# A change to a kernel

A Trainium2 kernel in Tile. Each change is traced through the code before it is run; then its result is given, and at the end why.

## The inputs

From the reference program:

~~~python
kernel_name = 'mk_xattn_ffn_d1_seqx_r4_61b588'
~~~

The reference program's inputs, by name, type and shape:

~~~text
x: float32 [4, 1024, 256]
ctx_1024: float32 [4, 77, 256]
fside_Bx16_0: float32 [4, 16]
L0_xattn_ln1_w: float32 [256]
L0_xattn_ln1_b: float32 [256]
L0_xattn_ln2_w: float32 [256]
L0_xattn_ln2_b: float32 [256]
L0_xattn_Wq: float32 [256, 1024]
L0_xattn_Wkv: float32 [256, 2048]
L0_xattn_Wout: float32 [1024, 256]
L0_ffn_Wr: float32 [256, 9]
L0_ffn_Wg: float32 [9, 256, 704]
L0_ffn_Wu: float32 [9, 256, 704]
L0_ffn_Wd: float32 [9, 704, 256]
~~~

## The kernel

This version passes the check below. Parts that the changes do not touch are left out, as marked.

~~~python
from contextlib import ExitStack
import concourse.bass as bass
import concourse.tile as tile
from concourse import mybir
from concourse.masks import make_identity
from concourse._compat import with_exitstack
F32 = mybir.dt.float32
I32 = mybir.dt.int32
U32 = mybir.dt.uint32
AF = mybir.ActivationFunctionType
ALU = mybir.AluOpType
AX = mybir.AxisListType
P = 128
EPS = 1e-5
NOWHERE = 1 << 20
@with_exitstack
def kernel_body(
    ctx: ExitStack,
    tc: tile.TileContext,
    x: bass.AP,
    ctx_in: bass.AP,
    fside: bass.AP,
# ... lines 23 to 34 left out
):
    nc = tc.nc
    B, N, D = x.shape
    J = ctx_in.shape[1]
    H = fside.shape[1]
    INNER = wq.shape[1]
    DH = INNER // H
    E, _, FF = wg.shape
    C = D // P
    NP = H // 2
    TOK = B * N
    TB = 512
    NS = TB // P
    NG = TOK // TB
    GPB = N // TB
    NF = FF // P
    FT = FF - NF * P
    HJ = H * J
    JA = 64
    JR = J - JA
    NR = 2
    HR = H // NR
    KC = NP + NR
    W = 16
    N2 = NP // 2
    NA = KC * P
    KT = KC + C
    Q = 32
    NQ = P // Q
    N_SUB = NG * NS
    LAG = 3
    DE = D + E
    HB = TB // J
    banks = [(h, min(HB, H - h)) for h in range(0, H, HB)]
    assert banks[-1][1] * J + E <= TB
    assert N2 == 4
    assert FT == 64 and DH == 64 and C == 2 and JR <= W and H * W == NR * P and B * W == JA
    ATT_SCALE = DH**-0.5
    V = P // 4
    QMAX = (2 * TOK + E * (V - 1)) // V
    QMIN = 2 * TOK // V
    NPAIR, EARLY, QUADS, ONES, FLEX, QUART = 26, 6, 6, 7, 5, 2
    PAIRS = NPAIR - EARLY - 2 * QUADS
    PARTS = {"early": 1, "quad": 1, "quad2": 1, "pair": 1, "one": 1, "flex": 2, "quart": 4}
    assert QMAX == 8 * NPAIR + 4 * (ONES + FLEX + QUART)
    assert QMIN - 7 * E > 8 * (NPAIR - 2) and QMIN - 8 * (NPAIR - 1) > 6 * E
    assert NPAIR - EARLY - E > 2 * (QUADS - 1)
    assert QMIN - 8 * NPAIR - 3 * E > 4 * (ONES - 2) and 2 * FLEX >= E + 1 and 4 * QUART >= E - 1
    LP = TOK + 3 * P
    WORDS = 4
    ROWS = E * LP + (ONES + 1) * P
    assert ROWS % P == 0 and LP % 2 == 0
    G_EARLY = NG - 4
    assert E * (2 * P - 1) + 2 * P * (EARLY - 1) < 2 * G_EARLY * TB
    x_v = x.flatten_outer_dims().rearrange("(g p s) d -> g p s d", p=P, s=NS)
    out_r = out.flatten_outer_dims()
    out_v = out_r.rearrange("(g p s) d -> g p s d", p=P, s=NS)
    ctx.enter_context(tc.manual_schedule())
    const = ctx.enter_context(tc.tile_pool(name="const", bufs=1))
    dram = ctx.enter_context(tc.tile_pool(name="dram", bufs=1, space=bass.MemoryType.DRAM))
    y_d = dram.tile([TOK, D], F32, name="y_d")
    u_d = dram.tile([P, NP * DE], F32, name="u_d")
    a_d = [dram.tile([P, KT * P], F32, name=f"a_d{i}") for i in range(2)]
    list_d = dram.tile([ROWS, WORDS], I32, name="list_d")
    ident = const.tile([P, P], F32, name="ident")
    make_identity(nc, ident)
    eps_t = const.tile([P, 1], F32, name="eps_t")
    nc.vector.memset(eps_t, EPS)
    ones = const.tile([P, P], F32, name="ones")
    nc.vector.memset(ones, 1.0)
    seen = const.tile([P, E], F32, name="seen")
    nc.vector.memset(seen, 0.0)
    tab = ctx.enter_context(tc.tile_pool(name="tab", bufs=1))
    ps_mm = ctx.enter_context(tc.tile_pool(name="ps_mm", bufs=5, space=bass.MemoryType.PSUM))
    ps_sc = ctx.enter_context(tc.tile_pool(name="ps_sc", bufs=1, space=bass.MemoryType.PSUM))
    assert len(banks) == 3
    stat = ctx.enter_context(tc.tile_pool(name="stat", bufs=4))
    halves = [ExitStack() for _ in range(2)]
    ctx.enter_context(halves[1])
    attention = ctx.enter_context(ExitStack())
    BH = B // 2
    def strips(out, left, right, **kw):
        for a in range(0, P, Q):
            nc.tensor.matmul(out[a : a + Q], left(a), right, **kw)
    def mm_tile(name):
        return ps_mm.tile([P, TB], F32, tag="mm", name=name)
    turn_of = [0]
    def bank_tile(name):
        turn_of[0] = (turn_of[0] + 1) % 8
        if turn_of[0] < 5:
            return mm_tile(name)
        k = turn_of[0] - 5
        return ps_sc.tile([P, TB], F32, tag=f"sc{k}", name=name)
    def evict(k, dst, src):
        if k % 2:
            nc.vector.tensor_copy(dst, src)
        else:
            nc.scalar.copy(dst, src)
    g_half, u_half = {}, {}
    for i in (1, 0):
        apool = halves[i].enter_context(tc.tile_pool(name=f"apool{i}", bufs=1))
        g_half[i] = apool.tile([P, BH, C, HJ + E], F32, name=f"g{i}")
        u_half[i] = apool.tile([P, BH, KC, DE], F32, name=f"u{i}")
    g_sb = [g_half[b // BH][:, b % BH] for b in range(B)]
    u_sb = [u_half[b // BH][:, b % BH] for b in range(B)]
    WARM = 6
    idle = u_half[0][:, 0, 0, :D]
    nc.vector.memset(idle, 0.0)
    def warm(ks):
        for k in ks:
            nc.tensor.matmul(
                bank_tile(f"warm{k}")[:, :D], idle[:, :P], idle, start=True, stop=True
            )
    warm(range(2 * WARM // 3))
    rank = const.tile([P, NS, E], F32, name="rank")
    base = const.tile([P, NS, E], F32, name="base")
# ... lines 151 to 153 left out
    def moments(src, n, name):
        k = src.shape[1]
        st = stat.tile([P, k, 6], F32, tag="bn", name=f"bn_{name}")
        mv = stat.tile([P, k, 2], F32, tag="mv", name=f"mv_{name}")
        for i in range(k):
            nc.vector.bn_stats(st[:n, i, :], src[:n, i, :])
        for i in range(k):
            nc.vector.bn_aggr(mv[:n, i, :], st[:n, i, :])
        return mv
    pools = {}
    zs, an_of, lines = [], [], []
    def open_attention():
        for name, bufs in (("qpool", 2), ("rpool", 2)):
            pools[name] = attention.enter_context(tc.tile_pool(name=name, bufs=bufs, side="right"))
        q = pools["qpool"]
        zs.extend(q.tile([P, D], F32, name=f"z{i}", bufs=1) for i in range(2))
        an_of.append(q.tile([P, KT * P], F32, name="an", bufs=1))
        for z in zs + [an_of[0][:, NA:]]:
            nc.gpsimd.memset(z[:, D - 1 : D], 1.0)
        for i in range(3):
            lines.append(
                [q.tile([P, NS, WORDS], F32, name=f"line{i}_{k}", bufs=1) for k in range(2)]
            )
            for t in lines[-1]:
                nc.gpsimd.memset(t.bitcast(I32), NOWHERE)
        for an in an_of:
            nc.gpsimd.memset(an[:, H * JA : NA], 0.0)
    xg = {}
    pools["xpool"] = attention.enter_context(tc.tile_pool(name="xpool", bufs=4, side="right"))
    def load_x(g):
        xg[g] = pools["xpool"].tile([P, NS, D], F32, tag="x", name=f"x{g}")
        nc.sync.dma_start(out=xg[g], in_=x_v[g])
    zscale, zstats = {}, {}
    def query_stats(g, s):
        if g not in zstats:
            zstats[g] = stat.tile([P, NS, 6], F32, tag="bnq", name=f"bn_q{g}", bufs=2)
        return nc.vector.bn_stats(zstats[g][:, s, :], xg[g][:, s, :])
    def query_variance(g):
        st = zstats.pop(g)
        mv = stat.tile([P, NS, 2], F32, tag="mvq", name=f"mv_q{g}", bufs=3)
        for s in range(NS):
            nc.vector.bn_aggr(mv[:, s, :], st[:, s, :])
        var = stat.tile([P, NS], F32, tag="qvar", name=f"qvar{g}")
        nc.vector.tensor_scalar(var, mv[:, :, 1], 1.0 + EPS, EPS * EPS, ALU.mult, ALU.add)
        zscale[g] = [mv, var]
    def query_root(g):
        sd = stat.tile([P, NS], F32, tag="qsd", name=f"qsd{g}")
        nc.scalar.activation(sd, zscale[g][1], AF.Sqrt)
        zscale[g].append(sd)
    def off_mean(name, g, mv, r):
        o = stat.tile([P, NS], F32, tag=name, name=f"{name}{g}")
        nc.vector.scalar_tensor_tensor(o, mv[:, :, 0], -1.0, r, ALU.mult, ALU.mult)
        return o
    def query_scale(g):
        mv, _, sd = zscale[g]
        r = stat.tile([P, NS], F32, tag="qr", name=f"qr{g}")
        nc.vector.reciprocal(r, sd)
        zscale[g] = (off_mean("qo", g, mv, r), r, sd)
    zTs, exs, sms, lgs, aTs, nmx, fstats, pscs = {}, {}, {}, {}, {}, {}, {}, {}
    def query(i):
        g, s = divmod(i, NS)
        o, r, _ = zscale[g]
        z = zs[i % 2] if i < LAG else an_of[0][:, NA:]
        nc.scalar.activation(
            z[:, : D - 1], xg[g][:, s, : D - 1], AF.Identity,
            bias=o[:, s : s + 1], scale=r[:, s : s + 1],
        )
    def query_turn(i):
        z = zs[i % 2]
        pz = mm_tile(f"pz{i}")
        for c in range(C):
            nc.tensor.transpose(pz[:, c * P : (c + 1) * P], z[:, c * P : (c + 1) * P], ident)
        zT = zTs[i] = pools["qpool"].tile([P, C, P], F32, tag="zT", name=f"zT{i}")
        nc.scalar.copy(zT.rearrange("p c t -> p (c t)"), pz[:, : C * P])
    def turned_query(i, c):
        if i < LAG:
            return lambda a: zTs[i][:, c, a : a + Q]
        return lambda a: aTs[i - LAG][:, a // Q, KC + c, :]
    def scores(i, k):
        h, n = banks[k]
        if k == 0:
            nmx[i] = stat.tile([P, H], F32, tag="mx", name=f"mx{i}")
        psc = pscs[k] = ps_sc.tile([P, TB], F32, tag=f"sc{k}", name=f"psc{i}_{k}")
        w = n * J + (E if h + n == H else 0)
        for c in range(C):
            strips(
                psc[:, :w], turned_query(i, c), g_sb[i // NS // GPB][:, c, h * J : h * J + w],
                start=(c == 0), stop=(c == C - 1),
            )
        nc.vector.tensor_reduce(
            nmx[i][:, h : h + n], psc[:, : n * J].rearrange("p (h j) -> p h j", h=n), AX.X,
            ALU.max, negate=True,
        )
    def exponentials(i, k):
        h, n = banks[k]
        if k == 0:
            exs[i] = pools["qpool"].tile([P, H, J], F32, tag="ex", name=f"ex{i}")
            sms[i] = stat.tile([P, H], F32, tag="sm", name=f"sm{i}")
        for q in range(n):
            nc.scalar.activation(
                exs[i][:, h + q, :], pscs[k][:, q * J : (q + 1) * J], AF.Exp,
                bias=nmx[i][:, h + q : h + q + 1], accum_out=sms[i][:, h + q : h + q + 1],
            )
    def queries_logits(i):
        g, s = divmod(i, NS)
        if s == 0:
            lgs[g] = pools["rpool"].tile([P, NS, E], F32, tag="lg", name=f"lg{g}")
        n = banks[-1][1] * J
        nc.scalar.activation(
            lgs[g][:, s, :], pscs[len(banks) - 1][:, n : n + E], AF.Copy,
            scale=zscale[g][2][:, s : s + 1],
        )
    def attention_weights(i):
        ex, sm = exs.pop(i), sms.pop(i)
        rs = stat.tile([P, H], F32, tag="rs", name=f"rs{i}")
        nc.vector.reciprocal(rs, sm)
        an = an_of[0]
        nc.vector.tensor_tensor(
            an[:, : H * JA].rearrange("p (h j) -> p h j", h=H), ex[:, :, 0:JA],
            rs.unsqueeze(2).to_broadcast([P, H, JA]), ALU.mult,
        )
        four = H // N2
        nc.vector.tensor_tensor(
            an[:, H * JA : NA].rearrange("p (m w n) -> p n m w", w=W, n=N2)[:, :, :, :JR],
            ex[:, :, JA:J].rearrange("p (n m) j -> p n m j", n=N2),
            rs.rearrange("p (n m) -> p n m", n=N2).unsqueeze(3).to_broadcast([P, N2, four, JR]),
            ALU.mult,
        )
    def weights_turn(i):
        turned = pools["qpool"].tile([P, NQ, KT, Q], F32, tag="anT", name=f"anT{i}", bufs=1)
        nc.vector.transpose(turned, an_of[0].rearrange("p (k q t) -> p q k t", q=NQ, t=Q))
        nc.sync.dma_start(out=a_d[i % 2], in_=turned.rearrange("p q k t -> p (q k t)"))
    def weights_back(i):
        aT = aTs[i] = pools["qpool"].tile([P, NQ, KT, Q], F32, tag="aT", name=f"aT{i}")
        there = a_d[i % 2]
        by_key = there.rearrange("(a i) (q m) -> q i a m", i=Q, q=NQ)
        for q in range(NQ):
            nc.sync.dma_start(
                out=aT[q * Q : (q + 1) * Q].rearrange("i a k t -> i a (k t)"), in_=by_key[q]
            )
    pos = {}
    def values(i):
        b = i // NS // GPB
        aT = aTs.pop(i)
        po = pos[i] = mm_tile(f"po{i}")
        for n in range(KC):
            strips(
                po[:, :DE], lambda a: aT[:, a // Q, n, :], u_sb[b][:, n, :],
                start=(n == 0), stop=(n == KC - 1),
            )
    def attended(i):
        g, s = divmod(i, NS)
        po = pos.pop(i)
        nc.vector.tensor_tensor(xg[g][:, s, :], po[:, :D], xg[g][:, s, :], ALU.add)
        nc.vector.tensor_tensor(lgs[g][:, s, :], po[:, D:DE], lgs[g][:, s, :], ALU.add)
    def residual_stats(i):
        g, s = divmod(i, NS)
        if s == 0:
            fstats[g] = stat.tile([P, NS, 6], F32, tag="bnf", name=f"bn_f{g}", bufs=2)
        nc.vector.bn_stats(fstats[g][:, s, :], xg[g][:, s, :])
    vsides = ExitStack()
    vside = vsides.enter_context(tc.tile_pool(name="vside", bufs=1))
    with ExitStack() as kvs:
        kside = kvs.enter_context(tc.tile_pool(name="kside", bufs=1))
        crows = kside.tile([2, D], F32, name="crows")
        frows = kside.tile([2, B, NP], F32, name="frows")
# ... lines 320 to 322 left out
        junk = const.tile([P, 1], F32, name="junk")
        nc.scalar.activation(junk, eps_t, AF.Sqrt)
        wrow = kside.tile([P, D], F32, name="wrow")
        wq_sb = kside.tile([P, C, INNER], F32, name="wq_sb")
        wk_sb = kside.tile([P, C, INNER], F32, name="wk_sb")
        QT = 4
        brow = vside.tile([P, NP // QT, B * J], F32, name="brow")
        wv_sb = vside.tile([P, C, INNER], F32, name="wv_sb")
        wo_sb = vside.tile([P, NP, DE], F32, name="wo_sb")
        assert B == NS
        cx, cn = (pools["xpool"].tile([P, B, D], F32, tag="x", name=n) for n in ("cx", "cn"))
# ... lines 334 to 347 left out
        nrow = kside.tile([1, D], F32, name="nrow")
        nc.gpsimd.dma_start(out=nrow, in_=ln2_w.rearrange("(o d) -> o d", o=1))
        qb = kside.tile([P, C, P // QT], F32, name="qb")
        nc.gpsimd.memset(qb, 0.0)
        nc.gpsimd.dma_start(out=qb[:, :, 0], in_=ln2_b.rearrange("(c p) -> p c", p=P))
        wr_sb = vside.tile([P, C, E], F32, name="wr_sb")
        wr_last = vside.tile([P, E], F32, name="wr_last")
        nc.gpsimd.dma_start(out=wr_sb, in_=wr.rearrange("(c p) e -> p c e", p=P))
        nc.gpsimd.dma_start(out=wr_last, in_=wr[D - 1 : D, :].to_broadcast([P, E]))
        cst = kside.tile([P, B, 6], F32, name="cst")
        cmv = kside.tile([P, B, 2], F32, name="cmv")
# ... lines 359 to 362 left out
        csd = kside.tile([P, B], F32, name="csd")
        cr = kside.tile([P, B], F32, name="cr")
        cm = kside.tile([P, B], F32, name="cm")
        nc.scalar.activation(csd[:J], cmv[:J, :, 1], AF.Sqrt, bias=eps_t[:J])
        wqT = kside.tile([P, NP, D], F32, name="wqT")
        cT = vside.tile([P, C, B * J], F32, name="cT")
        cwb = kside.tile([P, C, 2], F32, name="cwb")
        warm(range(2 * WARM // 3, WARM))
        two = kside.tile([2, 2, P // 2], F32, name="two")
        nc.vector.tensor_copy(two, ident[:2, :2].unsqueeze(2).to_broadcast([2, 2, P // 2]))
        def turn_queries(k):
            pt = bank_tile(f"pwq{k}")
            for n in range(2):
                for c in range(C):
                    nc.tensor.transpose(
                        pt[:, n * D + c * P : n * D + (c + 1) * P],
                        wq_sb[:, c, (2 * k + n) * P : (2 * k + n + 1) * P], ident,
                    )
            return pt
        wlast = kside.tile([P, NP], F32, name="wlast")
        def scale_queries(k, pt):
            two = slice(2 * k, 2 * k + 2)
            nc.vector.tensor_tensor(
                wqT[:, two, :], pt.rearrange("p (n d) -> p n d", n=2),
                wrow.unsqueeze(1).to_broadcast([P, 2, D]), ALU.mult,
            )
            nc.vector.tensor_scalar(wlast[:, two], wqT[:, two, D - 1], -1.0, None, ALU.mult)
        def take_last(k):
            for n in (2 * k, 2 * k + 1):
                nc.scalar.activation(
                    wqT[:, n, :], wqT[:, n, :], AF.Identity, bias=wlast[:, n : n + 1]
                )
# ... lines 395 to 432 left out
        shift = kside.tile([P, NP, B], F32, name="shift")
        scale1 = kside.tile([P, NP, B], F32, name="scale1")
        def rows_to_all():
            pfs, pw = bank_tile("pfs"), bank_tile("pw")
            nc.tensor.matmul(
                pfs[:, : B * NP], two.rearrange("r t p -> r (t p)"),
                frows.rearrange("r b n -> r (b n)"), start=True, stop=True,
            )
            nc.tensor.matmul(pw[:, :D], ones[:1, :], nrow, start=True, stop=True)
            nc.scalar.copy(wrow, pw[:, :D])
            heads = pfs[:, : B * NP].rearrange("p (b n) -> p n b", b=B)
            nc.vector.tensor_scalar(scale1, heads, ATT_SCALE, ATT_SCALE, ALU.mult, ALU.add)
            nc.vector.tensor_scalar(shift, heads, ATT_SCALE, None, ALU.mult)
        warm(range(WARM, WARM + 1))
        cfold_all = kside.tile([P, NP, P // QT], F32, name="cfold")
        nc.vector.memset(cfold_all, 0.0)
        cfold = cfold_all[:, :, : 2 * B].rearrange("p n (t b) -> p n t b", t=2)
        def place_of(n, t):
            k, q = divmod(n, N2)
            return (2 * q + t) * 2 + k
        crow = kside.tile([P, D], F32, name="crow")
        cq = kside.tile([P, NP], F32, name="cq")
        def small_offsets():
            pcq = bank_tile("pcq")
            for c in range(C):
                for q in range(QT):
                    nc.tensor.matmul(
                        pcq[q * P // QT : (q + 1) * P // QT, :D], qb[:, c, :],
                        wq_sb[:, c, q * quarter : (q + 1) * quarter],
                        start=(c == 0), stop=(c == C - 1),
                    )
            return pcq
        TURN = NP - NP // 2
        kT = kside.tile([P, NP, B * J], F32, name="kT")
        kTs = kside.tile([P, NP, B * J], F32, name="kTs")
# ... lines 468 to 499 left out
        def turn_offsets():
            pt = bank_tile("pcqt")
            for k in range(2):
                nc.tensor.transpose(
                    pt[:, k * P : (k + 1) * P], crow[:, k * P : (k + 1) * P], ident
                )
            return pt
        def take_offsets(pt):
            nc.vector.tensor_copy(
                cq.rearrange("p (q k) -> p q k", k=2),
                pt[:, : 2 * P].rearrange("p (k q r) -> p q k r", k=2, q=QT)[:, :, :, 0],
            )
        def fold_offsets():
            for t in range(2):
                half = slice(64 * t, 64 * t + 64)
                nc.vector.tensor_tensor(
                    cfold[half, :, t, :], scale1[half],
                    cq[half].unsqueeze(2).to_broadcast([64, NP, B]), ALU.mult,
                )
                nc.vector.tensor_tensor(
                    cfold[half, :, t, :], cfold[half, :, t, :], shift[half], ALU.add
                )
        wz = vside.tile([P, C, E], F32, name="wz")
        WC = 32
        wc_all = vside.tile([P, C, WC], F32, name="wc")
        nc.vector.memset(wc_all, 0.0)
        wc = wc_all[:, :, :E]
        mean = vside.tile([P, E], F32, name="mean")
        def router_mean():
            pm = bank_tile("pm")
            for c in range(C):
                nc.tensor.matmul(
                    pm[:, :E], ones, wr_sb[:, c, :], start=(c == 0), stop=(c == C - 1)
                )
            return pm
        def router_weights(pm):
            nc.vector.tensor_tensor(
                wz, wr_sb, wr_last.unsqueeze(1).to_broadcast([P, C, E]), ALU.subtract
            )
            nc.vector.tensor_scalar(mean, pm[:, :E], 1.0 / D, None, ALU.mult)
            nc.vector.tensor_tensor(
                wc, wr_sb, mean.unsqueeze(1).to_broadcast([P, C, E]), ALU.subtract
            )
        vals = vside.tile([P, NP, B, JA], F32, name="vals")
        vrem = vside.tile([P, NP, B, W], F32, name="vrem")
        urem = vside.tile([P, NP, DE], F32, name="urem")
        first = nc.gpsimd.memset(vrem, 0.0)
        tc.add_manual_dep(
# ... lines 548 to 551 left out
        before = const.tile([P, P], F32, name="before")
# ... lines 553 to 556 left out
        tok_i = const.tile([P, NS], I32, name="tok_i")
        nc.gpsimd.iota(tok_i, pattern=[[1, NS]], base=0, channel_multiplier=NS)
        def wide_iota(name, pattern, shape):
            i = vside.tile(shape, I32, name=f"{name}_i")
            nc.gpsimd.iota(i, pattern=pattern, base=0, channel_multiplier=0)
            return i, tab.tile(shape, F32, name=name)
        MOST = max(EARLY, QUADS, PAIRS, ONES, 2 * FLEX, 4 * QUART)
        num_i, num = wide_iota("num", [[1, MOST], [0, E]], [P, MOST, E])
        lane_i = tab.tile([P, 1], I32, name="lane_i")
        nc.gpsimd.iota(lane_i, pattern=[[0, 1]], base=0, channel_multiplier=1)
        lane, lane2, lane4, thirds = (
            tab.tile([P, 1], F32, name=n) for n in ("lane", "lane2", "lane4", "thirds")
        )
        past_lane = tab.tile([P, 5], F32, name="past_lane")
        lanes_of = {1: lane, 2: lane2, 4: lane4}
        part = {n: tab.tile([P, n], F32, name=f"part{n}") for n in (2, 4)}
# ... lines 573 to 585 left out
        PAD = 8
        sums = {}
        for name in ("early", "first", "quad", "pair", "one", "flex", "quart"):
            sums[name] = [tab.tile([P, PAD + E], F32, name=f"{name}_sum{k}") for k in range(5)]
            for t in sums[name]:
                nc.gpsimd.memset(t[:, :PAD], 0.0)
        fill = kside.tile([P, ROWS * WORDS // P], I32, name="fill")
# ... lines 593 to 628 left out
        def offset_rows(b, queues):
            nc.vector.tensor_copy(g_sb[b][:, :, HJ:], wz)
            for t in range(2):
                for k in range(NP // QT):
                    queues[t].dma_start(
                        out=g_sb[b][P - 1 : P, C - 1, :HJ].rearrange(
                            "p (q t k j) -> p q t k j", q=QT, t=2, j=J
                        )[:, :, t, k, :],
                        in_=brow.rearrange("(q r) k m -> q r k m", q=QT)[
                            :, t * B + b, k, b * J : (b + 1) * J
                        ],
                    )
        offset_rows(0, (nc.sync, nc.gpsimd))
        wopool = kvs.enter_context(tc.tile_pool(name="wopool", bufs=1))
        woT = wopool.tile([P, C, INNER], F32, name="woT")
        wl = wopool.tile([P, INNER // 4], F32, name="wl")
        def turn_wo(k, c):
            pt = bank_tile(f"pwo{k}_{c}")
            for q in range(TB // P):
                nc.tensor.transpose(
                    pt[:, q * P : (q + 1) * P], wo_sb[:, k + q, c * P : (c + 1) * P], ident
                )
            evict(c, woT[:, c, k * P : k * P + TB], pt)
        def wo_logits():
            pl = mm_tile("pwl")
            for c in range(C):
                for i in range(4):
                    nc.tensor.matmul(
                        pl[i * WC : (i + 1) * WC, :quarter], wc_all[:, c, :],
                        woT[:, c, i * quarter : (i + 1) * quarter],
                        start=(c == 0), stop=(c == C - 1),
                    )
            nc.vector.tensor_copy(wl, pl[:, :quarter])
        def turn_logits():
            pt = mm_tile("pwlt")
            for q in range(2):
                nc.tensor.transpose(
                    pt[:, q * P : (q + 1) * P], wl[:, q * P : (q + 1) * P], ident
                )
            nc.vector.tensor_copy(
                wo_sb[:, :, D:].rearrange("p (i q) e -> p i q e", i=4),
                pt[:, : 2 * P].rearrange("p (q i e) -> p i q e", q=2, i=4)[:, :, :, :E],
            )
        def context_values(k, new=mm_tile):
            n = k // 2 + k % 2 * N2
            pv = new(f"pv{n}")
            for c in range(C):
                w, kw = wv_sb[:, c, n * P : (n + 1) * P], dict(start=(c == 0), stop=(c == C - 1))
                if k < 2:
                    nc.tensor.matmul(pv[:, : B * J], w, cT[:, c, :], **kw)
                else:
                    strips(pv[:, : B * J], lambda a: w[:, a : a + Q], cT[:, c, :], **kw)
            src = pv[:, : B * J].rearrange("p (b j) -> p b j", b=B)
            evict(k, vals[:, n], src[:, :, 0:JA])
            evict(k, vrem[:, n, :, :JR], src[:, :, JA:J])
        def quarters_of(n, name, left, new):
            pus = [new(f"{name}_{t}") for t in range(2)]
            for k in range(2):
                for t, pu in enumerate(pus):
                    half = slice(64 * t, 64 * t + 64)
                    nc.tensor.matmul(
                        pu[64 * k : 64 * k + 64, :DE], left(n + k * N2)[half],
                        wo_sb[half, n + k * N2, :], start=True, stop=True,
                    )
            return pus
        def first_keys(b, n, new):
            pus = quarters_of(n, f"pu{b}_{n}", lambda m: vals[:, m, b, :], new)
            for t, pu in enumerate(pus):
                evict(t, u_sb[b][:, 2 * n + t, :], pu[:, :DE])
        def other_keys(n):
            pus = quarters_of(
                n, f"pur{n}", lambda m: vrem[:, m].rearrange("p b w -> p (b w)"), mm_tile
            )
            for t, pu in enumerate(pus):
                evict(t, urem[:, 2 * n + t, :], pu[:, :DE])
        def other_keys_there():
            nc.sync.dma_start(out=u_d, in_=urem.rearrange("p n d -> p (n d)"))
        def other_keys_placed(b):
            rows = u_d.rearrange("(k b w) (n m) -> k b (w n) m", b=B, w=W, n=N2)
            for k in range(2):
                nc.sync.dma_start(
                    out=u_sb[b][64 * k : 64 * k + 64, NP:, :],
                    in_=rows[k, b].rearrange("p (t d) -> p t d", t=2),
                )
        def fill(*what, new=mm_tile):
            for b, n in what:
                first_keys(b, n, new)
        def first_scores(k):
            scores(0, k)
            exponentials(0, k)
# ... lines 719 to 748 left out
    def rest_of_keys(*ns, last=False):
        for n in ns:
            other_keys(n)
        if last:
            other_keys_there()
# ... lines 754 to 762 left out
    END = max(left)[0]
    left[END, 2] = numbers
    def extra(i, k):
        left.get((i, k), lambda: None)()
    sent = []
    def after(i, others, reason):
        for other in others:
            tc.add_manual_dep(
                i.ins, other.ins.name,
                mybir.DependencyInfo(mybir.DependencyClass.Sync, mybir.DependencyReason.DATA),
                reason=reason,
            )
    PRODUCT = "product"
    wide = [P, NS, E]
    routed = {}
    def small(g, name, shape=(P, NS), dt=F32, **kw):
        return pools["rpool"].tile(list(shape), dt, tag=f"r_{name}", name=f"r_{name}{g}", **kw)
    def over(t):
        return t.unsqueeze(2).to_broadcast(wide)
    later = []
    def residual(g):
        def kept():
            nc.sync.dma_start(out=out_v[g], in_=xg[g])
        if g == NG - 2:
            later.append(kept)
        else:
            kept()
        mv = stat.tile([P, NS, 2], F32, tag="mvf", name=f"mv_f{g}", bufs=2)
        st = fstats.pop(g)
        for s in range(NS):
            yield nc.vector.bn_aggr(mv[:, s, :], st[:, s, :])
        routed[g] = dict(mv=mv)
    def root(g):
        sd = routed[g]["sd"] = small(g, "sd")
        nc.scalar.activation(sd, routed[g]["mv"][:, :, 1], AF.Sqrt, bias=eps_t)
    def logits(g):
        v = nc.vector
        r = routed[g]["r"] = small(g, "r")
        yield v.reciprocal(r, routed[g]["sd"])
        lg = lgs.pop(g)
        yield v.tensor_tensor(lg, lg, over(r), ALU.mult)
        mx, pb = small(g, "mx"), small(g, "pb", wide)
        routed[g]["pb"] = pb
        yield v.tensor_reduce(mx, lg, AX.X, ALU.max)
        yield v.tensor_tensor(pb, lg, over(mx), ALU.subtract)
    def exponential(g):
        nc.scalar.activation(routed[g]["pb"], routed[g]["pb"], AF.Exp)
    def normalised(g):
        y = pools["rpool"].tile([P, NS, D], F32, tag="y", name=f"y{g}", bufs=1)
        r = routed[g]["r"]
        o = off_mean("fo", g, routed[g]["mv"], r)
        for s in range(NS):
            yield nc.scalar.activation(
                y[:, s, :], xg[g][:, s, :], AF.Identity,
                bias=o[:, s : s + 1], scale=r[:, s : s + 1],
            )
        nc.sync.dma_start(out=y_d.rearrange("(g p s) d -> g p s d", p=P, s=NS)[g], in_=y)
    def choices(g):
# ... lines 821 to 846 left out
        tg = small(g, "tg", (P, NS), I32)
        nc.gpsimd.tensor_scalar(tg, tok_i, g * TB, None, ALU.add)
        entries = []
        for k in range(2):
            entry = lines[g % 3][k]
            entries.append(entry)
            nc.gpsimd.tensor_copy(
                entry.bitcast(I32)[:, :, 0 : 3 + k : 2 + k], tg.unsqueeze(2).to_broadcast([P, NS, 2])
            )
            yield v.tensor_tensor(entry[:, :, 1], m[k], rb, ALU.mult)
        routed[g].update(o=o, sel=sel, cums=cums, entries=entries)
    def ranks(g):
        pp = routed[g]["pp"] = mm_tile(f"pp{g}")
        sel, cums = routed[g]["sel"], routed[g]["cums"]
        for k, (w, what) in enumerate(((before, sel), (ones, cums))):
            strips(
                pp[:, : NS * E], lambda a: w[:, a : a + Q], what.rearrange("p s e -> p (s e)"),
                start=(k == 0), stop=(k == 1),
            )
    def places(g):
# ... lines 867 to 872 left out
        for k in range(2):
# ... lines 874 to 876 left out
            yield v.tensor_copy(place_i, place)
            for s in range(NS):
                pending.append((place_i, entries[k], s))
                if g < G_EARLY:
                    scatter()
    pending = []
    def scatter(behind=None):
        if not pending:
            return
        place_i, entry, s = pending.pop(0)
        i = nc.gpsimd.indirect_dma_start(
            out=list_d[:, :],
            out_offset=bass.IndirectOffsetOnAxis(ap=place_i[:, s : s + 1], axis=0),
            in_=entry.bitcast(I32)[:, s, :], in_offset=None,
            bounds_check=E * LP - 1, oob_is_err=False,
        )
        if behind is not None:
            after(i, [behind], "the lists' places go out one by one")
        apart(i, sent, "other places of the lists")
        apart(i, early_got, "an early block's places are those of earlier groups")
        sent.append(i)
    early_got = []
    def apart(i, others, reason):
        for other in others:
            tc.declare_no_dep(i.ins, other.ins, reason=reason)
    def row(name):
        return tab.tile([P, E], F32, name=name)
    def count_of(name):
        yield PRODUCT
        pc = mm_tile(f"pc_{name}")
        nc.tensor.matmul(pc[:, :E], ones, seen, start=True, stop=True)
        count = tabs[f"{name}_count"] = row(f"{name}_count")
        yield nc.vector.tensor_copy(count, pc[:, :E])
    tabs = {}
    NEAREST = 1.5 * 2**23
    def whole(dst, src, n, up=False):
        frac = (n - 1) / (2 * n)
        yield nc.vector.tensor_scalar(dst, src, 1 / n, frac if up else -frac, ALU.mult, ALU.add)
        yield nc.vector.tensor_scalar(dst, dst, NEAREST, -NEAREST, ALU.add, ALU.add)
    def summed(name, src):
        cur = sums[name][0]
        yield nc.vector.tensor_copy(cur[:, PAD:], src)
        for k in range(4):
            nxt = sums[name][k + 1]
            yield nc.vector.tensor_tensor(
                nxt[:, PAD:], cur[:, PAD:], cur[:, PAD - (1 << k) : PAD + E - (1 << k)], ALU.add
            )
            cur = nxt
        tabs[f"{name}_ends"] = cur[:, PAD:]
    def place(name, src, n, step, size, begin=None):
        v = nc.vector
        yield from summed(name, src)
        past = tab.tile([P, n, E], F32, name=f"{name}_past")
# ... lines 930 to 933 left out
        ef = tab.tile([P, n], F32, name=f"{name}_ef")
        yield v.tensor_reduce(ef, past, AX.X, ALU.add)
        ei = tab.tile([P, n], I32, name=f"{name}_ei")
# ... lines 937 to 939 left out
        yield v.tensor_scalar(weight, src, -float(step), float(size), ALU.mult, ALU.add)
        if begin is not None:
            yield v.tensor_tensor(weight, weight, begin, ALU.subtract)
            yield v.tensor_tensor(
# ... lines 944 to 946 left out
        at = tab.tile([P, n], F32, name=f"{name}_at")
# ... lines 948 to 955 left out
        if parts > 1:
            split_at = at.rearrange("p (m h) -> p m h", h=parts)
            n //= parts
            at = tab.tile([P, n], F32, name=f"{name}_both")
# ... lines 960 to 964 left out
        ai = tab.tile([P, n], I32, name=f"{name}_ai")
        yield v.tensor_copy(ai, at)
        tabs[name] = (ei, ai)
        if name == "quad":
            second = tab.tile([P, n], I32, name="quad2_ai")
# ... lines 970 to 972 left out
    def within(name, src, n, out):
        v = nc.vector
        yield v.tensor_tensor(out, src, tabs[f"{name}_ends"], ALU.subtract)
        yield v.tensor_scalar(out, out, float(n), 0.0, ALU.add, ALU.max)
        yield v.tensor_tensor(out, out, src, ALU.min)
    taken = row("taken")
    def early_blocks():
        yield from count_of("early")
        full = row("full")
        yield from whole(full, tabs["early_count"], 2 * P)
        yield from place("early", full, EARLY, P, LP // 2)
        yield from within("early", full, EARLY, taken)
    PLACES = "places"
    def late_blocks():
# ... lines 987 to 990 left out
        total = tab.tile([P, 1], F32, name="total")
# ... lines 992 to 1036 left out
    LEAD = 2
    LEAD_Y = LEAD + 1
    NB_W, NB_Y = LEAD + 2, LEAD_Y + 1
    TS = 2 * P
    FA = 4 * P
    FB = FF - FA
    SETS = 3
    KINDS = {"Q": ("quad", "quad2"), "P": ("pair",), "O": ("one",), "F": ("flex",), "X": ("quart",)}
    made = {k: 0 for k in PARTS}
    blocks = [(2, i, "early") for i in range(EARLY)]
    uppers, turn_set = {}, 0
    order = "QO PF PO QX PO QF PF PO QX PO QF PF"
    for step in order.replace(" ", ""):
        for kind in KINDS[step]:
            uppers[len(blocks)] = [(turn_set + k) % SETS for k in range(PARTS[kind] - 1)]
            turn_set += PARTS[kind] - 1
            blocks.append((2 if step in "QP" else 1, made[kind], kind))
            made[kind] += 1
    for nh, kind in ((2, "quad"), (1, "one"), (2, "quad2"), (1, "one"), (2, "pair")):
        blocks.append((nh, made[kind], kind))
        made[kind] += 1
    assert list(made.values()) == [0, QUADS, QUADS, PAIRS, ONES, FLEX, QUART]
    NBLK = len(blocks)
    LAST = NBLK - 1
# ... lines 1061 to 1071 left out
    def of(tiles, j):
        return tiles[j % len(tiles)]
    def open_late():
        attention.close()
        pool = ctx.enter_context(tc.tile_pool(name="late", bufs=1, side="right"))
        for n in range(SETS):
            for key, shape in (("w", [P, C, 2 * FF]), ("d", [P, NF + 1, D])):
                late[key, n] = pool.tile(shape, F32, name=f"{key}_up{n}")
            nc.gpsimd.memset(late["d", n][0:64, NF, :], 0.0)
    def open_experts():
        for name, bufs in (("wpool", LEAD + 1), ("fpool", 1), ("spool", 2)):
            pools[name] = ctx.enter_context(tc.tile_pool(name=name, bufs=bufs))
        f = pools["fpool"]
        hids.extend(f.tile([P, NF + 1, TS], F32, name=f"hid{i}") for i in range(2))
        wds.extend(f.tile([P, NF + 1, D], F32, name=f"wd{i}") for i in range(NB_W))
        yins.extend(f.tile([P, 2, D], F32, name=f"yin{i}") for i in range(NB_Y))
        ids.extend(f.tile([P, b[0], WORDS], I32, name=f"ids{j}") for j, b in enumerate(blocks))
        for t in hids + wds:
            nc.gpsimd.memset(t[0:64, NF, :], 0.0)
        for t in yins:
            nc.gpsimd.memset(t, 0.0)
    partly = []
    quads, next_down = {}, [0]
    def weights(j, in_parts=False):
# ... lines 1096 to 1101 left out
        else:
            w = pools["wpool"].tile([P, C, 2 * FF], F32, tag="wgu", name=f"wgu{j}")
# ... lines 1104 to 1116 left out
    def weights_upper(k):
        def begin(j):
            _, i, kind = blocks[j]
            sets = uppers.get(j, ()) if j < LAST else ()
            if k <= len(sets):
                at = PARTS[kind] * i + len(sets) - k + 1
                n = sets[-k]
                advance(load(tabs[kind][0][0:1, at : at + 1], late["w", n], late["d", n]))
        return begin
# ... lines 1126 to 1143 left out
    def gather(dst, src, offsets, bound=None):
        kw = {} if bound is None else dict(bounds_check=bound - 1, oob_is_err=False)
        return nc.gpsimd.indirect_dma_start(
            out=dst, out_offset=None, in_=src,
            in_offset=bass.IndirectOffsetOnAxis(ap=offsets, axis=0), **kw,
        )
    def tokens(j):
        nh, i, kind = blocks[j]
        while j == EARLY and pending:
            scatter()
        got = gather(
            ids[j].rearrange("p h t -> p (h t)"), lists[nh], tabs[kind][1][:, i : i + 1]
        )
        if j in (0, EARLY):
            after(got, sent, "all places of the lists")
        if j < EARLY:
            apart(got, sent[2 * NS * G_EARLY :], "an early block's places are those of earlier groups")
            early_got.append(got)
    def inputs(j):
        for h in range(blocks[j][0]):
            bound = TOK if j >= EARLY else G_EARLY * TB
            gather(of(yins, j)[:, h, :], y_d[:bound, :], ids[j][:, h, 0:1], bound)
    def turned_tile(j):
        xT = xTs[j] = pools["spool"].tile([P, C, TS], F32, tag="xT", name=f"xT{j}")
        return xT
    def turning(j):
        nh, xT = blocks[j][0], turned_tile(j)
        for a in range(0, P, Q):
            for q in range(0, P, Q):
                yield nc.vector.transpose(
                    xT[q : q + Q].rearrange("p c (h t) -> p h c t", t=P)[:, :nh, :, a : a + Q],
                    of(yins, j)[a : a + Q].rearrange("p h (c d) -> p h c d", d=P)[
                        :, :nh, :, q : q + Q
                    ],
                )
    def turn(j):
        nh, xT = blocks[j][0], turned_tile(j)
        px = ps_sc.tile([P, TB], F32, tag="sc0", name=f"px{j}").rearrange("p (c t) -> p c t", c=C)
        for c in range(C):
            for h in range(nh):
                nc.tensor.transpose(
                    px[:, c, h * P : (h + 1) * P], of(yins, j)[:, h, c * P : (c + 1) * P], ident
                )
        nc.scalar.copy(xT[:, :, : nh * P], px[:, :, : nh * P])
    UP = [FF + FB + f * P for f in range(FA // P)] + [FF + FT + f * P for f in range(NF - FA // P)]
    def hidden_pair(j, also={}, upcoming=iter(())):
        (w,), xT, hid = wgus.pop(j), xTs.pop(j), hids[j % 2]
        for f in range(NF + 1):
# ... lines 1192 to 1198 left out
            sl = pools["spool"].tile([P, TS], F32, tag="sl", name=f"sl{j}_{f}")
            if f < NF:
                nc.scalar.activation(sl, pg[:, 0, :], AF.Silu)
                made = nc.vector.tensor_tensor(hid[:, f, :], pg[:, 1, :], sl, ALU.mult)
                for _ in range((0, 4)[f > 0] if not j else 2 if j > 1 else 0):
                    scatter(made)
            else:
                nc.scalar.activation(sl[64:128, :], pg[0:64, 0, :], AF.Silu)
# ... lines 1207 to 1213 left out
    def hidden_thin(j, upcoming=iter(())):
        (w,), xT, hid = wgus.pop(j), xTs.pop(j), of(hids, j)
        for f in range(0, NF + 1, 2):
# ... lines 1217 to 1225 left out
            sl = pools["spool"].tile([P, TS], F32, tag="sl", name=f"sl{j}_{f}").rearrange(
# ... lines 1227 to 1239 left out
    def lanes(of_experts):
        n = P // len(of_experts)
        return [slice(h * n, (h + 1) * n) for h in range(len(of_experts))]
    def hidden_one(j, upcoming=iter(())):
        ws, xT = wgus.pop(j), xTs.pop(j)
        hs = hss[j] = pools["spool"].tile([P, NF + 1, P], F32, tag="hs", name=f"hs{j}", bufs=1)
# ... lines 1246 to 1258 left out
        for to, gate, up, n in ((FA, 0, FB + FT, FB - FT), (FF, FB - FT, FB, FT)):
# ... lines 1260 to 1263 left out
    def hidden_turn(j):
        hs, hid = hss.pop(j), of(hids, j)
        for a in range(0, P, Q):
            for q in range(0, P, Q):
                n = NF + (q >= P - FT)
                nc.vector.transpose(hid[q : q + Q, :n, a : a + Q], hs[a : a + Q, :n, q : q + Q])
    def down(j):
        ds, hid, nh = downs.pop(j), of(hids, j), blocks[j][0]
        co = cos[j] = pools["spool"].tile([P, 2, D], F32, tag="co", name=f"co{j}", bufs=3)
# ... lines 1273 to 1283 left out
    def down_tile(j, h):
        po_next[0] = 3 - po_next[0]
        return ps_sc.tile([P, TB], F32, tag=f"sc{po_next[0]}", name=f"po{j}_{h}")
    def rounds_of(j):
        return [(j, 0)] if PARTS[blocks[j][2]] == 1 else [(j, 2), (j, 3)]
    def adding(j, word):
        sent = []
        for h in range(blocks[j][0]):
            i = nc.gpsimd.indirect_dma_start(
                out=out_r, out_offset=bass.IndirectOffsetOnAxis(ap=ids[j][:, h, word : word + 1], axis=0),
                in_=cos[j][:, h, :], in_offset=None, bounds_check=TOK - 1, oob_is_err=False,
                compute_op=ALU.add,
            )
            for other in sent:
                tc.declare_no_dep(i.ins, other.ins, reason="other rows of the output")
            sent.append(i)
    STEP, HOLD = 12, 3
    rest, held = [], [0]
    def pump():
# ... lines 1303 to 1305 left out
        for _ in range(STEP if rest else 0):
            got = next(rest[0], None)
            if got is None:
                rest.pop(0)
                if not rest:
                    fetch()
                return
# ... lines 1313 to 1315 left out
            if got is PLACES:
                while pending:
                    scatter()
                return
    UPPER = [(f"upper{k}", weights_upper(k), LEAD + k) for k in range(1, SETS + 1)]
    ahead = {n: 0 for n in ("weights", "inputs", "tokens", *(n for n, _, _ in UPPER))}
    def fetch(in_parts=False):
# ... lines 1323 to 1327 left out
        ):
            if name == "inputs":
                while ahead["tokens"] < min(now[0] + lead_y + 1, end):
                    tokens(ahead["tokens"])
                    ahead["tokens"] += 1
            while ahead[name] < min(now[0] + lead + 1, end):
                fn(ahead[name], in_parts) if name == "weights" else fn(ahead[name])
                ahead[name] += 1
    now = [0]
    po_next = [2]
    def known():
        return NBLK if "quart" in tabs else EARLY + 2 if "quad2" in tabs else EARLY
    def advance(what, n=None):
        for _ in range(n) if n is not None else iter(int, 1):
            if next(what, None) is None:
                return True
        return False
    def routing(g):
        yield from residual(g)
        root(g)
        yield from logits(g)
        exponential(g)
        yield from normalised(g)
        yield from choices(g)
        yield from listed(g)
    def listed(g):
        yield PRODUCT
        ranks(g)
        yield from places(g)
    chosen, early = None, None
    for i in range(N_SUB + 1):
        g, s = divmod(i, NS)
        now_on = i < N_SUB
        d = i - LAG
        gr, sr = divmod(i - LAG + 1, NS)
        q = gr - 1
        if now_on:
            if i:
                scores(i, 0)
                exponentials(i, 0)
                extra(i, 0)
            if 0 < i < LAG - 1:
                query_turn(i + 1)
        if i > 0:
            attention_weights(i - 1)
        if now_on and i:
            scores(i, 1)
            exponentials(i, 1)
            extra(i, 1)
        if i > 0:
            weights_turn(i - 1)
        if 1 < i < 2 + B:
            other_keys_placed(i - 2)
        if i >= N_SUB - 1:
            weights_back(i - 1)
        for fn in later if not now_on else ():
            fn()
        if gr >= 0 and sr == 1 and q > 0:
            ranks(q - 1)
        if now_on:
            if i:
                scores(i, 2)
                exponentials(i, 2)
                queries_logits(i)
            for j in (2, LAG) if not i else (i + LAG,) if i + LAG < N_SUB else ():
                query(j)
            if i:
                extra(i, 2)
            if i == END:
# ... lines 1397 to 1399 left out
        if d > 0:
            residual_stats(d - 1)
        if i - LAG + 1 == (G_EARLY + 1) * NS + 2:
            early = early_blocks()
            advance(early, 2)
        if d >= 0:
            values(d)
        if s == 0 and 0 < g and g + 1 < NG:
            query_scale(g + 1)
        if s == 1 and g + 2 < NG:
            load_x(g + 2)
        if s == 3 and g + 2 < NG:
            for k in range(NS):
                query_stats(g + 2, k)
        if gr >= 0 and sr == 0 and q > 0:
            advance(chosen)
        if gr >= 0 and sr == 1:
            if g + 2 < NG:
                query_variance(g + 2)
# ... lines 1419 to 1424 left out
            if q > 0:
                advance(places(q - 1))
        if gr >= 0 and sr == 2 and q >= 0:
            advance(logits(q))
            exponential(q)
            advance(normalised(q))
        if early is not None:
            if advance(early, 3 if sr == 3 else 9):
                early = None
                now[0] = -1
                fetch(in_parts=True)
        elif partly and i < N_SUB - 1 and advance(partly[0], 1):
            partly.pop(0)
        if 0 < i < N_SUB - 1:
            weights_back(i - 1)
        if gr >= 0 and sr == 3 and q >= 0:
            chosen = choices(q)
            advance(chosen, 14)
        if d >= 0:
            attended(d)
        if i == BH * GPB * NS + LAG - 1:
            halves[0].close()
            open_experts()
    for parts in partly:
        advance(parts)
    def listed_second_last():
        yield from choices(NG - 2)
        yield from listed(NG - 2)
    def late_values(i):
        residual_stats(i - 1)
        values(i)
        attended(i)
    def last_values():
        late_values(N_SUB - 1)
        residual_stats(N_SUB - 1)
        rest.append(routing(NG - 1))
        rest.append(late_blocks())
    rest.append(listed_second_last())
    in_first = {0: [lambda: late_values(N_SUB - 2)], 3: [last_values], 4: [lambda: turn(1)]}
    delayed = []
    for j in range(LAST):
        now[0] = j
        if j == EARLY:
            assert not rest
            open_late()
        fetch()
        upcoming = turning(j + 1) if j >= EARLY else iter(())
        if blocks[j][0] == 2:
            hidden_pair(j, {} if j else in_first, upcoming)
        elif blocks[j][2] == "one":
            hidden_thin(j, upcoming)
        else:
            hidden_one(j, upcoming)
        if 0 < j < EARLY:
            turn(j + 1)
        advance(upcoming)
# ... lines 1481 to 1486 left out
        if j in hss:
            hidden_turn(j)
    assert not delayed
    hidden_pair(LAST, {1: [lambda: down(LAST - 1), lambda: adding(*rounds_of(LAST - 1)[0])]})
    down(LAST)
    adding(*rounds_of(LAST)[0])
_INS = [
# ... lines 1494 to 1498 left out
_OUTS = [((4, 1024, 256), "float32")]
def kernel(**inputs):
# ... lines 1501 to 1507 left out
    for name in _INS:
        a = _np.ascontiguousarray(inputs[name])
        arrays[f"in_{name}_dram"] = a
        args.append(nc.dram_tensor(f"in_{name}_dram", a.shape, _mybir.dt.from_np(a.dtype), kind="ExternalInput").ap())
    for i, (shape, dtype) in enumerate(_OUTS):
        dt = _mybir.dt.from_np(_np.dtype(dtype))
        args.append(nc.dram_tensor(f"out_{i}_dram", shape, dt, kind="ExternalOutput").ap())
    with _tile.TileContext(nc) as tc:
        kernel_body(tc, *args)
    r = _run(nc, [arrays], core_ids=[0])
    got = tuple(r.results[0][f"out_{i}_dram"] for i in range(len(_OUTS)))
    return got[0]
~~~

## The check

Each version is built for the chip and then run in the instruction-level simulator with its race detector on. The run must end, and the outputs must be finite and agree with the reference within bounds. A version can fail by a data race, a semaphore race, a deadlock, NaN or inf, wrong values, a read of memory that it has not written, or a refusal by the build. The simulator fills memory that was never written with NaN and refuses most reads of bytes that still belong to an earlier tile. Tile gives a tile its slot at its first write; tiles of one tag take their slots in the order in which the code first writes them, while other ready work may be reordered; a deadlock over slots is found when the kernel is built. The race detector takes semaphore waits and drains, with what follows from them, as order. Queue order serves between TensorE's matmuls and transposes, except in the row-tile case below; on another engine it does not order a compute instruction's write after an earlier compute instruction's read, whatever the distance. It also counts as data races, when nothing orders them, two engines on one PSUM bank and 32-partition quadrant, reads included; two matmuls from different row tiles of one tiling mode into one bank and quadrant; and two Pool instructions in which different Q7 cores both read or both write the same 16 partitions, the cores being counted from each operand's start partition. A wait on an engine's compute instruction covers its earlier compute instructions. Most reads of SBUF or PSUM bytes last written under another tensor's name are refused, padding included.

## Change 1, to the kernel above

~~~diff
--- before.py
+++ after.py
@@ -63,6 +63,7 @@
     NQ = P // Q
     N_SUB = NG * NS
     LAG = 3
+    RIDE = LAG + 2
     DE = D + E
     HB = TB // J
     banks = [(h, min(HB, H - h)) for h in range(0, H, HB)]
@@ -168,6 +169,7 @@
         q = pools["qpool"]
         zs.extend(q.tile([P, D], F32, name=f"z{i}", bufs=1) for i in range(2))
         an_of.append(q.tile([P, KT * P], F32, name="an", bufs=1))
+        nc.gpsimd.memset(an_of[0][:, H * JA :], 0.0)
         for z in zs + [an_of[0][:, NA:]]:
             nc.gpsimd.memset(z[:, D - 1 : D], 1.0)
         for i in range(3):
@@ -176,8 +178,6 @@
             )
             for t in lines[-1]:
                 nc.gpsimd.memset(t.bitcast(I32), NOWHERE)
-        for an in an_of:
-            nc.gpsimd.memset(an[:, H * JA : NA], 0.0)
     xg = {}
     pools["xpool"] = attention.enter_context(tc.tile_pool(name="xpool", bufs=4, side="right"))
     def load_x(g):
@@ -213,7 +213,7 @@
     def query(i):
         g, s = divmod(i, NS)
         o, r, _ = zscale[g]
-        z = zs[i % 2] if i < LAG else an_of[0][:, NA:]
+        z = zs[i % 2] if i < RIDE else an_of[0][:, NA:]
         nc.scalar.activation(
             z[:, : D - 1], xg[g][:, s, : D - 1], AF.Identity,
             bias=o[:, s : s + 1], scale=r[:, s : s + 1],
@@ -226,7 +226,7 @@
         zT = zTs[i] = pools["qpool"].tile([P, C, P], F32, tag="zT", name=f"zT{i}")
         nc.scalar.copy(zT.rearrange("p c t -> p (c t)"), pz[:, : C * P])
     def turned_query(i, c):
-        if i < LAG:
+        if i < RIDE:
             return lambda a: zTs[i][:, c, a : a + Q]
         return lambda a: aTs[i - LAG][:, a // Q, KC + c, :]
     def scores(i, k):
@@ -240,7 +240,7 @@
                 psc[:, :w], turned_query(i, c), g_sb[i // NS // GPB][:, c, h * J : h * J + w],
                 start=(c == 0), stop=(c == C - 1),
             )
-        nc.vector.tensor_reduce(
+        return nc.vector.tensor_reduce(
             nmx[i][:, h : h + n], psc[:, : n * J].rearrange("p (h j) -> p h j", h=n), AX.X,
             ALU.max, negate=True,
         )
@@ -281,8 +281,9 @@
         )
     def weights_turn(i):
         turned = pools["qpool"].tile([P, NQ, KT, Q], F32, tag="anT", name=f"anT{i}", bufs=1)
-        nc.vector.transpose(turned, an_of[0].rearrange("p (k q t) -> p q k t", q=NQ, t=Q))
+        made = nc.vector.transpose(turned, an_of[0].rearrange("p (k q t) -> p q k t", q=NQ, t=Q))
         nc.sync.dma_start(out=a_d[i % 2], in_=turned.rearrange("p q k t -> p (q k t)"))
+        return made
     def weights_back(i):
         aT = aTs[i] = pools["qpool"].tile([P, NQ, KT, Q], F32, tag="aT", name=f"aT{i}")
         there = a_d[i % 2]
@@ -877,8 +878,6 @@
             yield v.tensor_copy(place_i, place)
             for s in range(NS):
                 pending.append((place_i, entries[k], s))
-                if g < G_EARLY:
-                    scatter()
     pending = []
     def scatter(behind=None):
         if not pending:
@@ -1149,7 +1148,7 @@
         )
     def tokens(j):
         nh, i, kind = blocks[j]
-        while j == EARLY and pending:
+        while pending and (j == EARLY or len(sent) < 2 * NS * G_EARLY):
             scatter()
         got = gather(
             ids[j].rearrange("p h t -> p (h t)"), lists[nh], tabs[kind][1][:, i : i + 1]
@@ -1366,16 +1365,18 @@
                 scores(i, 0)
                 exponentials(i, 0)
                 extra(i, 0)
-            if 0 < i < LAG - 1:
+            if 0 < i < RIDE - 1:
                 query_turn(i + 1)
         if i > 0:
             attention_weights(i - 1)
         if now_on and i:
-            scores(i, 1)
+            scatter(scores(i, 1))
             exponentials(i, 1)
             extra(i, 1)
         if i > 0:
-            weights_turn(i - 1)
+            turned = weights_turn(i - 1)
+            if now_on:
+                scatter(turned)
         if 1 < i < 2 + B:
             other_keys_placed(i - 2)
         if i >= N_SUB - 1:
@@ -1389,8 +1390,10 @@
                 scores(i, 2)
                 exponentials(i, 2)
                 queries_logits(i)
-            for j in (2, LAG) if not i else (i + LAG,) if i + LAG < N_SUB else ():
-                query(j)
+            if i + 2 < RIDE:
+                query(i + 2)
+            if RIDE <= i + LAG < N_SUB:
+                query(i + LAG)
             if i:
                 extra(i, 2)
             if i == END:
~~~

### Trace

1. The diff, hunk by hunk.
- `RIDE = LAG + 2` = 5.
- `open_attention`: a GpSimd memset of `an[:, H*JA:]` to 0 now comes before the 1.0 memsets, and the old memset of `[H*JA:NA]` is removed.
- `query`: writes `zs[i % 2]` for i < 5, otherwise `an[:, NA:]`.
- `turned_query`: reads `zTs[i]` (tag zT, bufs 2) for i < 5, otherwise `aTs[i - 3]`.
- `scores` and `weights_turn` return their VectorE instruction.
- `places` no longer calls `scatter()` and only fills `pending`.
- `tokens` drains `pending` while `len(sent) < 2*NS*G_EARLY`.
- Main loop: `query_turn` runs for i = 1..3, and each of trips 1 to 31 has two `scatter(behind)` calls. `query(i+2)` runs for i = 0..2 and `query(i+3)` for i = 2..28.

2. Numbers. B=4, N=1024, D=256, TOK=4096, NS=4, NG=8, N_SUB=32, G_EARLY=4. N2=4 gives NP=8, H=16, KC=10, NA=1280, KT=12. `an` is 1536 columns, H*JA=1024, and the threshold is 2·4·4 = 32.

3. The memsets. The zero fill covers columns 1024..1535. `nc.gpsimd.memset(z[:, D - 1 : D], 1.0)` then writes column 1280+255 = 1535. Both start at partition 0 with 128 partitions, so each Q7 core writes the same 16 partitions in both. The fill comes first in code and Tile tracks the write-after-write, so 1.0 stays. `weights_turn(0)` at trip 1 reads all of `an`. Columns 1280..1534 are no longer written by `query(3)` at that point. Are they unwritten? The new zero fill covers them, which closes the question.

4. Which query rides in which transpose? `query(i + LAG)` writes `an` late in trip i. `weights_turn(i)` runs in trip i+1 and carries it into `aT[i]`, which `scores(i+3)` reads as `aTs[i+3-LAG]`.
- Trip 2: `query(5)` goes through `weights_turn(2)` in trip 3 and `weights_back(2)` at the end of trip 3. `scores(5, ·)` reads `aTs[2]` in trip 5, before `values(2)` pops it (d=2).
- Trip 28: `query(31)` reaches `aT[28]`, which is read in trip 31.
- `aT[0]` and `aT[1]` carry zeros in chunks 10 and 11, and `values` reads only n < KC.

The indices agree.

5. The `zs` and `zT` rotation.
- Trip 0: `query(2)` writes zs[0].
- Trip 1: `query_turn(2)` reads zs[0], then `query(3)` writes zs[1].
- Trip 2: `query_turn(3)`, then `query(4)` writes zs[0], after its reader in trip 1.
- Trip 3: `query_turn(4)`.

Queries 0 and 1 and their turns are in left-out lines. zT has two slots. zT3 is written in trip 2, after the last read of zT1 by `scores(1, 2)`. zT4 is written in trip 3, after `scores(2, 2)`. Each slot's readers precede the new write in code, so no slot cycle forms.

6. Is `zscale[1]` final when `query(4)` runs in trip 2? The old code issued `query(4)` in trip 1 (i+LAG). The printed `query_scale(g + 1)` fires only for g>0, so group 1's scale was set up earlier, in left-out lines. A later call still finds the triple. `xg[1]` is first changed by `attended(4)` in trip 7, well after this read.

7. When does `pending` fill? With gr, sr = divmod(i−2, 4) and q = gr−1, `places(q - 1)` runs at sr==1, q>0.
- places(0): i=11, places(1): 15, places(2): 19, places(3): 23, places(4): 27, places(5): 31.
- Each adds 2·4 = 8 entries, after both scatters of that trip.
- Draining at two a trip, group 0 leaves in trips 12–15. In trip 15 the last two go before `places(1)`.
- Group 1 leaves in trips 16–19, group 2 in 20–23, group 3 from trip 24 on and group 4 in 28–31. Group 5 stays pending after the loop.

8. Do `place_i` and `lines[g % 3]` survive the delay? `place_i` is allocated in left-out lines. All scatters of group g are issued before `places(g+1)` writes in the main loop, so a slot reuse there waits only on instructions already written. `choices(q)`, which rewrites lines[q%3], starts at sr==3. For q=3 that is trip 21, and group 0's scatters ended in trip 15. Tile orders the write after those reads. For groups 4 and 5 the scatters come no later than before.

9. The first gather. `early_blocks` starts when i−2 == 22, at i=24, and advances 9 steps a trip (3 at sr==3). It ends at some trip from 24 on, then `fetch` calls `tokens(0)`. At trip 24 `sent` holds 26 entries, so the new loop drains to 32, all from group 3. `after(got, sent, ...)` then orders gather 0 behind all of them. If `tokens(0)` falls after trip 27, `sent` also holds some of group 4, and the wait is merely wider.

10. Group 4's scatters against the early gathers. In the passing code no group ≥ 4 scatter precedes `hidden_pair(0)`. Now they sit between the early gathers in trips 28–31. A scatter declares `apart(i, early_got)`, and a gather with j<6 declares `apart(got, sent[32:])`. Both directions are therefore unordered DMAs on `list_d`.

Do their bytes overlap? `full` comes from `seen` at trip 24. By then `choices(4)` has not begun (trip 25), and the rest of `choices(3)` ran in trip 22. Early blocks are whole blocks of 256 places counted over groups 0–3, and group 4 takes ranks past those counts. The assertion `E*(2P−1) + 2P*(EARLY−1) < 2*G_EARLY*TB` ensures all six blocks are real, so none points at open places. The rows are disjoint. The early-table arithmetic is untouched.

11. For j=0, `after` covers all of `sent` while `apart` names `sent[32:]`. If both name the same pair, a sync edge and a no-dependency note coexist. The Trainium skill does not say how these combine. With the edge the pair is ordered, and without it the rows are disjoint by step 10. Gathers 1..5 read the rows of groups 0–3. Gather 0 sits earlier on the GpSimd queue and waits for those completions, and these gathers carry no `apart` for `sent[:32]`.

12. New waits. Each scatter that the main loop issues through a `scatter(behind)` call waits on a `tensor_reduce` or `transpose` written just before it, and edges point backward in code order. VectorE work that waits on a scatter (the rewrite of `place_i` or an entry) is written after that scatter, so no cycle arises. At j==EARLY the `while pending` loop still drains everything before `after(got, sent)`. `hidden_pair` scatters simply find less pending, and `scatter` returns on an empty list. No tag is added or grown, so space is unchanged.

13. Weighing. No fault follows from the printed lines. The riskiest new access is group 4's scatter into `list_d` beside the early gathers. It is closed by the disjoint rows of step 10 and, for groups 0–3, by the drain in `tokens` with `after(got, sent, ...)`. The lesser risks are the read of `an[:, NA:]` in trip 1, closed by the new memset, and the left-out prologue. The forecast is a pass.

Verdict before the run: it passes the check (chance of passing: 77 in 100).

### Result

The version passed the check.

## Why change 1 passed

A near version read memory that it had not written, or went out of bounds:

~~~text
RuntimeError: Attempt to read data for sbuf tensor an_600 (id: 112) accessed memory that's potentially conflicting with
  - cfold_223 (line 449, id: 45)
  - crow_225 (line 455, id: 46)
~~~

From that version to this one:

~~~diff
--- before.py
+++ after.py
@@ -170,4 +170,5 @@
         zs.extend(q.tile([P, D], F32, name=f"z{i}", bufs=1) for i in range(2))
         an_of.append(q.tile([P, KT * P], F32, name="an", bufs=1))
+        nc.gpsimd.memset(an_of[0][:, H * JA :], 0.0)
         for z in zs + [an_of[0][:, NA:]]:
             nc.gpsimd.memset(z[:, D - 1 : D], 1.0)
@@ -178,6 +179,4 @@
             for t in lines[-1]:
                 nc.gpsimd.memset(t.bitcast(I32), NOWHERE)
-        for an in an_of:
-            nc.gpsimd.memset(an[:, H * JA : NA], 0.0)
     xg = {}
     pools["xpool"] = attention.enter_context(tc.tile_pool(name="xpool", bufs=4, side="right"))
~~~

The weak place is the tail `an[:, NA:]`, columns 1280 to 1535. `weights_turn` transposes all 1536 columns of `an`, first in trip 1. In the original kernel `query(LAG)` in trip 0 wrote columns 1280 to 1534 before that read. With `z = zs[i % 2] if i < RIDE else an_of[0][:, NA:]`, the first query to reach the tail is `query(5)`, late in trip 2, after `weights_turn(0)` and `weights_turn(1)`.

The line `nc.gpsimd.memset(an_of[0][:, H * JA :], 0.0)` writes columns 1024 to 1535 under the name `an`. It stands before the 1.0 memset, so column 1535 keeps its 1.0.

The near version kept `nc.gpsimd.memset(an[:, H * JA : NA], 0.0)`, which ends at column 1279, so 255 columns stayed unwritten. Its message names `an_600` against `cfold_223` and `crow_225`, earlier tiles of the `kside` pool. It names no instruction, but the only read of `an` in the printed code is the transpose in `weights_turn`, first in trip 1.

The deciding rule is the checker's and the message shows it: most reads of bytes last written under another tensor's name are refused, and this one was. By the code, those chunks of `aT[0]` and `aT[1]` feed no matmul, since `values` reads n < KC and `scores` uses `zTs` for i < 5. The effect of the stale read on a chip is not run.

The trace in hindsight. Step 3 decided it: it found columns 1280 to 1534 without their old writer and closed the gap with the new fill. Step 13 ranked this below the `list_d` scatters, but it is where the near version failed.

Step 4 says `aT[0]` and `aT[1]` "carry zeros in chunks 10 and 11". Column 1535, in chunk 11, holds 1.0. The finding stands, because no matmul reads those chunks of `aT[0]` and `aT[1]`.

Steps 5, 6, 8 and 10 rested on left-out lines: the prologue, the `place_i` allocation and the update of `seen`. Step 8's "All scatters of group g are issued before `places(g+1)` writes" is also not shown for group 5, whose entries are still pending after the loop while `places(6)` runs from `rest` through partly left-out lines. The pass shows that none of these points made a fault in the simulator's run. It does not show how the edge and the no-dependency note of step 11 combine.

To carry over. When a change postpones the first write to part of a tile that an instruction reads whole, list which columns are written under that tile's name before the first whole read. Where a fill is widened over a preset constant column, check that the fill comes first.
